# A change to a kernel

A Trainium2 kernel in Tile. Each change is traced through the code before it is run; then its result is given, and at the end why.

## The inputs

From the reference program:

~~~python
kernel_name = 'mk_cond_resid_d2_seqx_r8_66e575'
~~~

The reference program's inputs, by name, type and shape:

~~~text
x: float32 [8, 128, 512]
itok_B_0_15: int32 [8]
itok_Bx16_0_63: int32 [8, 16]
itok_B_207_1644: int32 [8]
L0_cond_weight: float32 [16, 512, 512]
L1_cond_Wq: float32 [4096, 512]
L1_cond_Wk: float32 [1024, 512]
L1_cond_Wv: float32 [1024, 512]
L1_cond_Wo: float32 [512, 4096]
L1_cond_q_norm_w: float32 [128]
L1_cond_k_norm_w: float32 [128]
L1_cond_k_cache: float32 [64, 32, 8, 128]
L1_cond_v_cache: float32 [64, 32, 8, 128]
~~~

## The kernel

This version passes the check below. Lines that stand in the diff are not repeated here, as marked.

~~~python
import math
from contextlib import ExitStack
import numpy as np
import concourse.bass as bass
import concourse.tile as tile
from concourse import mybir
from concourse.masks import make_identity
from concourse._compat import with_exitstack
FP = mybir.dt.float32
I32 = mybir.dt.int32
AF = mybir.ActivationFunctionType
ALU = mybir.AluOpType
AX = mybir.AxisListType
PSUM = bass.MemoryType.PSUM
P = 128
B = 8
S = 128
HID = 512
KC = HID // P
D = 128
HQ, HK = 32, 8
REP = HQ // HK
PAGES, PSIZE, NPP = 64, 32, 16
# ... lines 24 to 29 stand in the diff
GQ = HQ // G
THETA = 10000.0
EPS = 1e-6
SCALE = 1.0 / float(np.sqrt(D))
NEG = -1e30
TWO_PI_1 = 6.28125
TWO_PI_2 = math.floor((2 * math.pi - TWO_PI_1) * 2**20) / 2**20
TWO_PI_3 = 2 * math.pi - TWO_PI_1 - TWO_PI_2
ROUND = 1.5 * 2**23
PI_BELOW = 3.1415925
@with_exitstack
def lora_then_paged_attention(
    ctx: ExitStack,
    tc: tile.TileContext,
    x: bass.AP,
    adapter_ids: bass.AP,
    block_table: bass.AP,
    seqlens: bass.AP,
    lora_w: bass.AP,
    wq: bass.AP,
    wk: bass.AP,
    wv: bass.AP,
    wo: bass.AP,
    q_norm_w: bass.AP,
    k_norm_w: bass.AP,
    k_cache: bass.AP,
    v_cache: bass.AP,
    inv_freq: bass.AP,
# ... lines 58 to 220 stand in the diff
            nc.vector.scalar_tensor_tensor(
# ... lines 222 to 310 stand in the diff
                t[:, :, hi : hi + H2],
                SW[:, table, b, lo : lo + H2].unsqueeze(1).to_broadcast([P, heads, H2]),
                ALU.mult,
# ... lines 314 to 449 stand in the diff
    "itok_Bx16_0_63",
    "itok_B_207_1644",
    "L0_cond_weight",
    "L1_cond_Wq",
    "L1_cond_Wk",
    "L1_cond_Wv",
    "L1_cond_Wo",
    "L1_cond_q_norm_w",
    "L1_cond_k_norm_w",
    "L1_cond_k_cache",
    "L1_cond_v_cache",
]
_OUT = ((B, S, HID), "float32")
def _inv_freq():
    e = np.arange(0, D, 2, dtype=np.float32) / np.float32(D)
    power = np.power(THETA, e.astype(np.float64)).astype(np.float32)
    return np.float32(1.0) / power
def kernel(**inputs):
    import concourse.bacc as bacc
    from concourse.bass_utils import run_bass_kernel_spmd
    nc = bacc.Bacc("TRN2", target_bir_lowering=False, num_devices=1)
    arrays = {f"in_{name}_dram": np.ascontiguousarray(inputs[name]) for name in _INS}
    arrays["in_inv_freq_dram"] = _inv_freq()
    args = [
        nc.dram_tensor(name, a.shape, mybir.dt.from_np(a.dtype), kind="ExternalInput").ap()
        for name, a in arrays.items()
    ]
    shape, dtype = _OUT
    args.append(
        nc.dram_tensor("out_0_dram", shape, mybir.dt.from_np(np.dtype(dtype)), kind="ExternalOutput").ap()
    )
    with tile.TileContext(nc) as tc:
        lora_then_paged_attention(tc, *args)
    r = run_bass_kernel_spmd(nc, [arrays], core_ids=[0])
    return r.results[0]["out_0_dram"]
~~~

## The check

Each version is built for the chip and then run in the instruction-level simulator with its race detector on. The run must end, and the outputs must be finite and agree with the reference within bounds. A version can fail by a data race, a semaphore race, a deadlock, NaN or inf, wrong values, a read of memory that it has not written, or a refusal by the build. The simulator fills memory that was never written with NaN and refuses most reads of bytes that still belong to an earlier tile. Tile gives a tile its slot at its first write; tiles of one tag take their slots in the order in which the code first writes them, while other ready work may be reordered; a deadlock over slots is found when the kernel is built.

## Change 1, to the kernel above

~~~diff
--- before.py
+++ after.py
@@ -24,6 +24,9 @@
 L = NPP * PSIZE
 LC = L // P
 LA = L + S
+Q4 = P // 4
+NC = LA // P
+QK = LA // 4
 NADAPT = 16
 G = 4
 GK = HK // G
@@ -58,163 +61,213 @@
     out: bass.AP,
 ):
     nc = tc.nc
-    const = ctx.enter_context(tc.tile_pool(name="const", bufs=1))
-    wts = ctx.enter_context(tc.tile_pool(name="wts", bufs=1))
-    stage = ctx.enter_context(tc.tile_pool(name="stage", bufs=3))
-    ps_sc = ctx.enter_context(tc.tile_pool(name="ps_sc", bufs=2, space=PSUM))
-    ps_tr = ctx.enter_context(tc.tile_pool(name="ps_tr", bufs=2, space=PSUM))
-    ps_mm = ctx.enter_context(tc.tile_pool(name="ps_mm", bufs=2, space=PSUM))
+    H2 = D // 2
+    GW = GK * D
+    def pool(name, bufs=1, **kw):
+        return ctx.enter_context(tc.tile_pool(name=name, bufs=bufs, **kw))
+    const = pool("const")
+    wts = pool("wts")
+    stage = pool("stage", 6)
+    lora = pool("lora")
+    cache = pool("cache")
+    values_p = pool("values", 2)
+    work = pool("work")
+    probs = pool("probs", 3)
+    turned = pool("turned", 2)
+    pts = pool("pts", 2)
+    small = pool("small", 2)
+    xch = pool("xch", 3, space=bass.MemoryType.DRAM)
+    ps_sc = pool("ps_sc", 2, space=PSUM)
+    ps_tr = pool("ps_tr", 2, space=PSUM)
+    ps_mm = pool("ps_mm", 2, space=PSUM)
+    ctx.enter_context(tc.manual_schedule())
+    ids_i = const.tile([P, B], I32, name="ids_i")
+    nc.sync.dma_start(out=ids_i, in_=adapter_ids.partition_broadcast(P))
+    acc = [const.tile([P, HID], FP, name=f"acc_{b}") for b in range(B)]
+    x1T = [const.tile([P, KC, S], FP, name=f"x1T_{b}") for b in range(B)]
+    def load_x(b, eng=None):
+        (eng or nc.sync).dma_start(out=acc[b], in_=x[b])
+    load_x(0, nc.scalar)
+    par = const.tile([P, 1], I32, name="par")
+    nc.gpsimd.iota(par, pattern=[[0, 1]], base=0, channel_multiplier=1)
     ident = const.tile([P, P], FP, name="ident")
     make_identity(nc, ident)
-    ids_i = const.tile([P, B], I32, name="ids_i")
-    nc.sync.dma_start(out=ids_i, in_=adapter_ids.partition_broadcast(P))
+    lora_ix = const.tile([P, HID // P, B], I32, name="lora_ix")
+    for t in range(HID // P):
+        nc.vector.scalar_tensor_tensor(
+            out=lora_ix[:, t, :],
+            in0=ids_i,
+            scalar=float(HID),
+            in1=par.to_broadcast([P, B]),
+            op0=ALU.mult,
+            op1=ALU.add,
+        )
+        if t:
+            nc.vector.tensor_scalar(
+                lora_ix[:, t, :], lora_ix[:, t, :], float(t * P), None, ALU.add
+            )
+    lora_rows = lora_w.rearrange("m o i -> (m o) i")
+    def weight_rows(kind, g, n):
+        if kind == "kv":
+            src = wk if n < 2 else wv
+            lo = g * GW + (n % 2) * P
+            return src[lo : lo + P, :]
+        if kind in ("q0", "q1"):
+            lo = (g * GQ + 4 * int(kind[1])) * D + n * P
+            return wq[lo : lo + P, :]
+        half = int(kind[1])
+        lo = (g * GQ + 4 * half) * D
+        return wo[n * P : (n + 1) * P, lo : lo + 4 * D]
+    def load_raw(dst, key):
+        kind, a, n = key
+        if kind == "lora":
+            nc.gpsimd.indirect_dma_start(
+                out=dst,
+                out_offset=None,
+                in_=lora_rows,
+                in_offset=bass.IndirectOffsetOnAxis(ap=lora_ix[:, n, a : a + 1], axis=0),
+            )
+        else:
+            nc.sync.dma_start(out=dst, in_=weight_rows(kind, a, n))
+    raw = {}
+    first = {}
+    for kind, pl, tag in (("kv", turned, "tp"), ("lora", turned, "tp"), ("q0", pts, "pT"), ("q1", pts, "pT")):
+        t = pl.tile([P, 4, REP, QK], FP, tag=tag, name=f"raw_{kind}")
+        first[kind] = t.rearrange("p a r k -> p (a r k)")
+    for n in range(4):
+        raw["lora", 0, n] = first["lora"][:, n * 512 : (n + 1) * 512]
+        load_raw(raw["lora", 0, n], ("lora", 0, n))
+    for kind in ("kv", "q0", "q1"):
+        for n in range(4):
+            raw[kind, 0, n] = first[kind][:, n * 512 : (n + 1) * 512]
+    steps = [(g, b) for g in range(G) for b in range(B)]
+    last = len(steps) - 1
+    TR = 0.11
+    turns_at = {}
+    def at(i, s, early, f, n=4, key=None):
+        turns_at.setdefault((i + s // 8, s % 8), []).append((early, n * TR, f, key))
+    def weights_at(i, s, early, *key):
+        at(i, s, early, lambda: turn_weights(key), key=key)
+    for i, (g, b) in enumerate(steps):
+        at(i, 0, True, lambda i=i: turn_q(i, 1))
+        at(i, 1, True, lambda i=i: turn_kc(i, 1))
+        at(i, 2, True, lambda i=i: turn_k(i, 1), 1)
+        if i < last:
+            at(i, 5, True, lambda i=i: turn_q(i + 1, 0))
+            at(i, 6, True, lambda i=i: turn_kc(i + 1, 0))
+            at(i, 6, False, lambda i=i: turn_k(i + 1, 0), 1)
+        if g == 0 and b + 2 < B:
+            at(i, 0, True, lambda b=b: turn_x(b + 2))
+            for n in range(4):
+                weights_at(i, n, False, "lora", b + 2, n)
+            at(i, 8, True, lambda b=b: turn_x1(b + 2))
+        if b == 0:
+            lo = 0 if i == 0 else 8
+            for n in range(4):
+                weights_at(i, lo + n // 2, False, "o0", g, n)
+            for n in range(4):
+                weights_at(i, lo + 2 + n // 2, False, "o1", g, n)
+        if b == B - 2 and g + 1 < G:
+            for k, kind in enumerate(("kv", "q0", "q1")):
+                for n in range(4):
+                    weights_at(i, 3 + 2 * k + n // 2, False, kind, g + 1, n)
+    ring = [("lora", 1, n) for n in range(4)]
+    for when in sorted(turns_at):
+        turns_at[when].sort(key=lambda t: not t[0])
+        ring += [t[3] for t in turns_at[when] if t[3]]
+    ring_at = [0]
+    used, loads_due = [0], [0]
+    def load_next():
+        if ring_at[0] < len(ring):
+            key = ring[ring_at[0]]
+            ring_at[0] += 1
+            t = stage.tile([P, 512], FP, tag="st", name="st_{}_{}_{}".format(*key))
+            load_raw(t, key)
+            raw[key] = t
+    for n in range(4):
+        load_raw(raw["kv", 0, n], ("kv", 0, n))
+    wn = const.tile([P, 2, D], FP, name="wn")
+    nc.scalar.dma_start(out=wn[:, 0, :], in_=q_norm_w.partition_broadcast(P))
+    nc.scalar.dma_start(out=wn[:, 1, :], in_=k_norm_w.partition_broadcast(P))
+    ivf = const.tile([P, H2], FP, name="ivf")
+    nc.scalar.dma_start(out=ivf, in_=inv_freq.partition_broadcast(P))
+    len_i = const.tile([P, B], I32, name="len_i")
+    nc.sync.dma_start(out=len_i, in_=seqlens.partition_broadcast(P))
     bt_i = const.tile([P, B * LC, 4], I32, name="bt_i")
     nc.sync.dma_start(
         out=bt_i.rearrange("p c q -> p (c q)"),
         in_=block_table.rearrange("b n -> (b n)").partition_broadcast(P),
     )
-    len_i = const.tile([P, B], I32, name="len_i")
-    nc.sync.dma_start(out=len_i, in_=seqlens.partition_broadcast(P))
-    acc = const.tile([P, B, HID], FP, name="acc")
-    for b in range(B):
-        nc.sync.dma_start(out=acc[:, b, :], in_=x[b])
-    wn = const.tile([P, 2, D], FP, name="wn")
-    nc.scalar.dma_start(out=wn[:, 0, :], in_=q_norm_w.partition_broadcast(P))
-    nc.scalar.dma_start(out=wn[:, 1, :], in_=k_norm_w.partition_broadcast(P))
-    ivf = const.tile([P, D // 2], FP, name="ivf")
-    nc.scalar.dma_start(out=ivf, in_=inv_freq.partition_broadcast(P))
-    par = const.tile([P, 1], I32, name="par")
-    nc.gpsimd.iota(par, pattern=[[0, 1]], base=0, channel_multiplier=1)
-    lora_ix = const.tile([P, B], I32, name="lora_ix")
-    nc.vector.scalar_tensor_tensor(
-        out=lora_ix,
-        in0=ids_i,
-        scalar=float(HID // 4),
-        in1=par.to_broadcast([P, B]),
-        op0=ALU.mult,
-        op1=ALU.add,
-    )
+    for n in range(4):
+        load_raw(raw["q0", 0, n], ("q0", 0, n))
+    load_x(1)
+    for n in range(4):
+        load_raw(raw["q1", 0, n], ("q1", 0, n))
+    load_x(2)
     slot = const.tile([P, 1], I32, name="slot")
     for r in range(4):
         nc.gpsimd.iota(
             slot[32 * r : 32 * r + 32, :], pattern=[[0, 1]], base=0, channel_multiplier=G
         )
     row_ix = const.tile([P, G, B * LC], I32, name="row_ix")
-    for r in range(4):
-        rows = slice(32 * r, 32 * r + 32)
-        nc.vector.scalar_tensor_tensor(
-            out=row_ix[rows, 0, :],
-            in0=bt_i[rows, :, r],
-            scalar=float(PSIZE * G),
-            in1=slot[rows, :].to_broadcast([32, B * LC]),
-            op0=ALU.mult,
-            op1=ALU.add,
-        )
-    for g in range(1, G):
-        nc.vector.tensor_scalar(row_ix[:, g, :], row_ix[:, 0, :], float(g), None, ALU.add)
-    flip = [0]
-    def evacuate(dst, src):
-        flip[0] += 1
-        if flip[0] % 3 == 0:
-            nc.vector.tensor_copy(dst, src)
-        else:
-            nc.scalar.copy(dst, src)
-    def transposed(dst, blocks, name):
-        t = ps_tr.tile([P, 4, P], FP, tag="tr", name=name)
-        n = len(blocks)
-        for j, blk in enumerate(blocks):
-            nc.tensor.transpose(t[:, j, :], blk, ident)
-        evacuate(dst, t[:, :n, :])
-    wqT = [None]
-    wkvT = [None]
-    woT = [None]
-    def prepare_qkv(g):
-        wqT[0] = wts.tile([P, KC, GQ * D], FP, tag="wqT", name=f"wqT_{g}")
-        wkvT[0] = wts.tile([P, KC, 2 * GK * D], FP, tag="wkvT", name=f"wkvT_{g}")
-        rows_q, rows_k = GQ * D, GK * D
-        pieces = [(wq[g * rows_q + r : g * rows_q + r + 256], wqT[0], r) for r in range(0, rows_q, 256)]
-        pieces.append((wk[g * rows_k : (g + 1) * rows_k], wkvT[0], 0))
-        pieces.append((wv[g * rows_k : (g + 1) * rows_k], wkvT[0], rows_k))
-        for n, (src, dst, at) in enumerate(pieces):
-            st = stage.tile([P, 2, HID], FP, tag="st", name=f"st_{g}_{n}")
-            nc.sync.dma_start(out=st, in_=src.rearrange("(t p) k -> p t k", p=P))
-            for t in range(2):
-                transposed(
-                    dst[:, :, at + t * P : at + (t + 1) * P],
-                    [st[:, t, c * P : (c + 1) * P] for c in range(KC)],
-                    f"wt_{g}_{n}_{t}",
-                )
-    def prepare_o(g):
-        woT[0] = wts.tile([P, GQ, HID], FP, tag="woT", name=f"woT_{g}")
-        for t in range(HID // P):
-            st = stage.tile([P, GQ, D], FP, tag="st", name=f"sto_{g}_{t}")
-            nc.sync.dma_start(
-                out=st.rearrange("p h d -> p (h d)"),
-                in_=wo[t * P : (t + 1) * P, g * GQ * D : (g + 1) * GQ * D],
-            )
-            for h in range(0, GQ, 4):
-                transposed(
-                    woT[0][:, h : h + 4, t * P : (t + 1) * P],
-                    [st[:, h + j, :] for j in range(4)],
-                    f"wot_{g}_{t}_{h}",
-                )
-    x1T = const.tile([P, KC, B * S], FP, name="x1T")
-    lora_rows = lora_w.rearrange("m (p j) i -> (m p) (j i)", j=4)
-    with tc.tile_pool(name="lora", bufs=2) as lora:
-        raw = {}
-        def gather_lora(b):
-            raw[b] = lora.tile([P, 4 * HID], FP, tag="wr", name=f"wr_{b}")
-            nc.gpsimd.indirect_dma_start(
-                out=raw[b],
-                out_offset=None,
-                in_=lora_rows,
-                in_offset=bass.IndirectOffsetOnAxis(ap=lora_ix[:, b : b + 1], axis=0),
-            )
-        gather_lora(0)
-        gather_lora(1)
-        prepare_qkv(0)
-        for b in range(B):
-            xT = lora.tile([P, KC, S], FP, tag="xT", name=f"xT_{b}")
-            transposed(xT, [acc[:, b, c * P : (c + 1) * P] for c in range(KC)], f"x_{b}")
-            wr = raw[b].rearrange("p (j i) -> p j i", j=4)
-            wT = lora.tile([P, KC, HID], FP, tag="wT", name=f"wT_{b}")
-            for c in range(KC):
-                transposed(
-                    wT[:, c, :].rearrange("k (p j) -> k j p", j=4),
-                    [wr[:, j, c * P : (c + 1) * P] for j in range(4)],
-                    f"lw_{b}_{c}",
-                )
-            if b + 2 < B:
-                gather_lora(b + 2)
-            y = ps_mm.tile([P, HID], FP, tag="mm", name=f"y_{b}")
-            for c in range(KC):
-                nc.tensor.matmul(
-                    y, lhsT=xT[:, c, :], rhs=wT[:, c, :], start=(c == 0), stop=(c == KC - 1)
-                )
-            nc.vector.tensor_tensor(acc[:, b, :], y, acc[:, b, :], ALU.add)
-            transposed(
-                x1T[:, :, b * S : (b + 1) * S],
-                [acc[:, b, c * P : (c + 1) * P] for c in range(KC)],
-                f"x1_{b}",
-            )
-    H2 = D // 2
+    val_ix = const.tile([P, G, B, NC], I32, name="val_ix")
+    nc.gpsimd.memset(val_ix[96:128, 0, :, :], 0)
+    bt_v = bt_i.rearrange("p (b r) q -> p b (r q)", b=B)
+    def row_numbers():
+        for r in range(4):
+            rows = slice(32 * r, 32 * r + 32)
+            nc.vector.scalar_tensor_tensor(
+                out=row_ix[rows, 0, :],
+                in0=bt_i[rows, :, r],
+                scalar=float(PSIZE * G),
+                in1=slot[rows, :].to_broadcast([32, B * LC]),
+                op0=ALU.mult,
+                op1=ALU.add,
+            )
+        for a in range(4):
+            rows = slice(Q4 * a, Q4 * a + Q4)
+            n = min(NC, NPP - NC * a)
+            nc.vector.scalar_tensor_tensor(
+                out=val_ix[rows, 0, :, 0:n],
+                in0=bt_v[rows, :, NC * a : NC * a + n],
+                scalar=float(PSIZE * G),
+                in1=slot[rows, :].unsqueeze(2).to_broadcast([Q4, B, n]),
+                op0=ALU.mult,
+                op1=ALU.add,
+            )
+        for g in range(1, G):
+            nc.vector.tensor_scalar(row_ix[:, g, :], row_ix[:, 0, :], float(g), None, ALU.add)
+            nc.vector.tensor_scalar(
+                val_ix[:, g, :, :], val_ix[:, 0, :, :], float(g), None, ALU.add
+            )
     CW = const.tile([P, 2, B, D], FP, name="CW")
     SW = const.tile([P, 2, B, D], FP, name="SW")
     len_f = const.tile([P, B], FP, name="len_f")
-    nc.vector.tensor_copy(len_f, len_i)
-    with tc.tile_pool(name="rope", bufs=1) as rp:
-        par_f = rp.tile([P, 1], FP, name="par_f")
+    key_no = const.tile([P, L], FP, name="key_no")
+    nc.gpsimd.iota(
+        key_no, pattern=[[1, L]], base=0, channel_multiplier=0, allow_small_or_imprecise_dtypes=True
+    )
+    mhalf = const.tile([P, GQ + GK], FP, name="mhalf")
+    nc.gpsimd.memset(mhalf, -0.5)
+    masks = [const.tile([P, LA], FP, name=f"mask_{n}") for n in range(2)]
+    for m in masks:
+        nc.gpsimd.memset(m[:, L:LA], 0.0)
+    def rope_tables():
+        nc.vector.tensor_copy(len_f, len_i)
+        par_f = const.tile([P, 1], FP, name="par_f")
         nc.vector.tensor_copy(par_f, par)
-        pos = rp.tile([P, B], FP, name="pos")
+        pos = const.tile([P, B], FP, name="pos")
         nc.vector.tensor_scalar(pos, len_f, par_f, None, ALU.add)
-        ang = rp.tile([P, B, H2], FP, name="ang")
+        def temp(tag):
+            t = work.tile([P, 4, D], FP, tag=tag, name=f"rope_{tag}")
+            return t.rearrange("p h (u d) -> p (h u) d", u=2)
+        ang, turns, sin, cos = temp("q0"), temp("q1"), temp("sq"), temp("sw")
         nc.vector.tensor_tensor(
             ang,
             pos.unsqueeze(2).to_broadcast([P, B, H2]),
             ivf.unsqueeze(1).to_broadcast([P, B, H2]),
             ALU.mult,
         )
-        turns = rp.tile([P, B, H2], FP, name="turns")
         nc.vector.tensor_scalar(turns, ang, 1.0 / (2 * math.pi), ROUND, ALU.mult, ALU.add)
         nc.vector.tensor_scalar(turns, turns, ROUND, None, ALU.subtract)
         for part in (TWO_PI_1, TWO_PI_2, TWO_PI_3):
@@ -222,89 +275,124 @@
                 out=ang, in0=turns, scalar=-part, in1=ang, op0=ALU.mult, op1=ALU.add
             )
         nc.vector.tensor_scalar(ang, ang, PI_BELOW, -PI_BELOW, ALU.min, ALU.max)
-        sin = rp.tile([P, B, H2], FP, name="sin")
         nc.scalar.activation(sin, ang, AF.Sin)
-        cos = rp.tile([P, B, H2], FP, name="cos")
         nc.scalar.activation(cos, ang, AF.Abs)
         nc.vector.tensor_scalar(cos, cos, -1.0, math.pi / 2, ALU.mult, ALU.add)
         nc.scalar.activation(cos, cos, AF.Sin)
-        for n in range(2):
+        for n in (1, 0):
             w1 = wn[:, n, 0:H2].unsqueeze(1).to_broadcast([P, B, H2])
             w2 = wn[:, n, H2:D].unsqueeze(1).to_broadcast([P, B, H2])
-            nc.vector.tensor_tensor(CW[:, n, :, 0:H2], cos, w1, ALU.mult)
-            nc.vector.tensor_tensor(CW[:, n, :, H2:D], cos, w2, ALU.mult)
+            nc.gpsimd.tensor_tensor(CW[:, n, :, 0:H2], cos, w1, ALU.mult)
+            nc.gpsimd.tensor_tensor(CW[:, n, :, H2:D], cos, w2, ALU.mult)
             nc.vector.tensor_tensor(SW[:, n, :, H2:D], sin, w1, ALU.mult)
             nc.vector.tensor_tensor(SW[:, n, :, 0:H2], sin, w2, ALU.mult)
             nc.vector.tensor_scalar(SW[:, n, :, 0:H2], SW[:, n, :, 0:H2], -1.0, None, ALU.mult)
-    key_no = const.tile([P, L], FP, name="key_no")
-    nc.gpsimd.iota(
-        key_no, pattern=[[1, L]], base=0, channel_multiplier=0, allow_small_or_imprecise_dtypes=True
-    )
-    mhalf = const.tile([P, GQ + GK], FP, name="mhalf")
-    nc.vector.memset(mhalf, -0.5)
-    cache = ctx.enter_context(tc.tile_pool(name="cache", bufs=2))
-    work = ctx.enter_context(tc.tile_pool(name="work", bufs=2))
-    probs = ctx.enter_context(tc.tile_pool(name="probs", bufs=2 * REP))
-    pts = ctx.enter_context(tc.tile_pool(name="pts", bufs=4))
-    small = ctx.enter_context(tc.tile_pool(name="small", bufs=4))
-    steps = [(g, b) for g in range(G) for b in range(B)]
+    pending = []
+    UNIT = 0.86
+    def transposed(name, blocks, dsts, copy=None):
+        t = ps_tr.tile([P, 4, P], FP, tag="tr", name=name)
+        for j, blk in enumerate(blocks):
+            nc.tensor.transpose(t[:, j, :], blk, ident)
+        for dst, lo, n in dsts:
+            (copy or nc.scalar.copy)(dst, t[:, lo : lo + n, :])
+    def chunks(ap):
+        return [ap[:, c * P : (c + 1) * P] for c in range(KC)]
+    wT = {}
+    def turn_weights(key, copy=None):
+        kind, a, n = key
+        used[0] += 1
+        if n == 0:
+            if kind == "lora":
+                wT[kind] = lora.tile([P, KC, HID], FP, tag="wT", name=f"wT_{a}")
+            else:
+                wT[kind] = wts.tile([P, 4, 512], FP, tag=kind, name=f"w_{kind}_{a}")
+        transposed(
+            "wt_{}_{}_{}".format(*key),
+            chunks(raw.pop(key)),
+            [(wT[kind][:, :, n * P : (n + 1) * P], 0, 4)],
+            copy,
+        )
+    def turn_x(b, copy=None):
+        xT[b] = lora.tile([P, KC, S], FP, tag="xT", name=f"xT_{b}")
+        transposed(f"x_{b}", chunks(acc[b]), [(xT[b], 0, 4)], copy)
+    def turn_x1(b, copy=None):
+        transposed(f"x1_{b}", chunks(acc[b]), [(x1T[b], 0, 4)], copy)
+    xT = {}
+    def group(name, pieces, after):
+        y = [None]
+        def piece(k, operands):
+            if k == 0:
+                if len(pending) > 1:
+                    run(pending)
+                y[0] = ps_mm.tile([P, HID], FP, tag="mm", name=name)
+            lhsT, rhs = operands()
+            nc.tensor.matmul(y[0], lhsT=lhsT, rhs=rhs, start=(k == 0), stop=(k == len(pieces) - 1))
+            if k == len(pieces) - 1:
+                after(y[0])
+        return [(UNIT, lambda k=k, o=o: piece(k, o)) for k, o in enumerate(pieces)]
+    def add_to_acc(b, store=False):
+        def after(y):
+            def add():
+                nc.vector.tensor_tensor(acc[b], y, acc[b], ALU.add)
+                if store:
+                    nc.sync.dma_start(out=out[b], in_=acc[b])
+            pending.append(add)
+        return after
+    def lora_y(b):
+        return group(
+            f"y_{b}",
+            [lambda c=c: (xT[b][:, c, :], wT["lora"][:, c, :]) for c in range(KC)],
+            add_to_acc(b),
+        )
     k_rows = k_cache.rearrange("n s (g h) d -> (n s g) (h d)", g=G)
     v_rows = v_cache.rearrange("n s (g h) d -> (n s g) (h d)", g=G)
-    GW = GK * D
     class Step:
-        pass
+        def __init__(self):
+            self.kT, self.qT, self.q, self.pT, self.oT = {}, {}, {}, {}, {}
+            self.qs, self.nqs = {}, {}
     st = [Step() for _ in steps]
-    def gather(i):
+    def gather_k(i, c):
         g, b = steps[i]
         s = st[i]
-        s.kc = cache.tile([P, LC, GW], FP, tag="kc", name=f"kc_{i}")
-        s.vc = cache.tile([P, LC, GW], FP, tag="vc", name=f"vc_{i}")
-        for dst, src in ((s.kc, k_rows), (s.vc, v_rows)):
-            for c in range(LC):
-                at = b * LC + c
-                nc.gpsimd.indirect_dma_start(
-                    out=dst[:, c, :],
-                    out_offset=None,
-                    in_=src,
-                    in_offset=bass.IndirectOffsetOnAxis(ap=row_ix[:, g, at : at + 1], axis=0),
-                )
-        s.mask = work.tile([P, LA], FP, tag="mask", name=f"mask_{i}")
-        nc.gpsimd.memset(s.mask[:, L:LA], 0.0)
+        if c == 0:
+            s.kc = cache.tile([P, LC, GW], FP, tag="kc", name=f"kc_{i}")
+        at = b * LC + c
+        nc.gpsimd.indirect_dma_start(
+            out=s.kc[:, c, :],
+            out_offset=None,
+            in_=k_rows,
+            in_offset=bass.IndirectOffsetOnAxis(ap=row_ix[:, g, at : at + 1], axis=0),
+        )
+    def gather_v(i, c):
+        g, b = steps[i]
+        s = st[i]
+        if c == 0:
+            s.vc = values_p.tile([P, NC, GW], FP, tag="vc", name=f"vc_{i}")
+        rows = P if c == 0 else 3 * Q4
+        nc.gpsimd.indirect_dma_start(
+            out=s.vc[0:rows, c, :],
+            out_offset=None,
+            in_=v_rows,
+            in_offset=bass.IndirectOffsetOnAxis(ap=val_ix[0:rows, g, b, c : c + 1], axis=0),
+        )
+    def place_v(i):
+        s = st[i]
+        for t in range(4):
+            nc.sync.dma_start(out=s.vc[3 * Q4 : P, 1 + t, :], in_=s.v[Q4 * t : Q4 * t + Q4, :])
+    def make_mask(i):
+        b = steps[i][1]
         nc.vector.tensor_scalar(
-            s.mask[:, 0:L], key_no, len_f[:, b : b + 1], NEG, ALU.is_ge, ALU.mult
-        )
-    def project(i, n):
-        g, b = steps[i]
-        s = st[i]
-        if n == 0:
-            s.q = work.tile([P, GQ, D], FP, tag="q", name=f"q_{i}")
-            s.k = work.tile([P, GK, D], FP, tag="k", name=f"k_{i}")
-            s.v = work.tile([P, GW], FP, tag="v", name=f"v_{i}")
-            s.ss = small.tile([P, GQ + GK], FP, tag="ss", name=f"ss_{i}")
-        y = ps_mm.tile([P, HID], FP, tag="mm", name=f"pj_{i}_{n}")
-        w, at = (wqT[0], n * 512) if n < 2 else (wkvT[0], 0)
-        for c in range(KC):
-            nc.tensor.matmul(
-                y,
-                lhsT=x1T[:, c, b * S : (b + 1) * S],
-                rhs=w[:, c, at : at + 512],
-                start=(c == 0),
-                stop=(c == KC - 1),
-            )
-        if n < 2:
-            heads, dst, table = 4, s.q[:, 4 * n : 4 * n + 4, :], 0
-            ss = s.ss[:, 4 * n : 4 * n + 4]
-        else:
-            heads, dst, table = GK, s.k, 1
-            ss = s.ss[:, GQ : GQ + GK]
-            nc.scalar.copy(s.v, y[:, GW : 2 * GW])
+            masks[i % 2][:, 0:L], key_no, len_f[:, b : b + 1], NEG, ALU.is_ge, ALU.mult
+        )
+    def rotate(i, y, dst, ss, table, heads):
+        b = steps[i][1]
         t = y[:, 0 : heads * D].rearrange("p (h d) -> p h d", d=D)
-        sq = work.tile([P, 4, D], FP, tag="sq", name=f"sq_{i}_{n}")
+        sq = work.tile([P, 4, D], FP, tag="sq", name=f"sq_{i}_{table}")
         nc.scalar.activation(sq[:, 0:heads, :], t, AF.Square)
         nc.vector.tensor_tensor(
             dst, t, CW[:, table, b, :].unsqueeze(1).to_broadcast([P, heads, D]), ALU.mult
         )
-        sw = work.tile([P, 4, D], FP, tag="sw", name=f"sw_{i}_{n}")
+        sw = work.tile([P, 4, D], FP, tag="sw", name=f"sw_{i}_{table}")
         for lo, hi in ((0, H2), (H2, 0)):
             nc.vector.tensor_tensor(
                 sw[:, 0:heads, lo : lo + H2],
@@ -314,136 +402,275 @@
             )
         nc.gpsimd.tensor_tensor(dst, dst, sw[:, 0:heads, :], ALU.add)
         nc.vector.tensor_reduce(ss, sq[:, 0:heads, :], AX.X, ALU.add)
-        if n == 2:
-            s.rs = small.tile([P, GQ + GK], FP, tag="rs", name=f"rs_{i}")
-            nc.vector.tensor_scalar(s.ss, s.ss, 1.0 / D, EPS, ALU.mult, ALU.add)
-            nc.gpsimd.tensor_tensor(s.rs, s.ss, mhalf, ALU.pow)
-            s.qs = small.tile([P, GQ], FP, tag="qs", name=f"qs_{i}")
-            s.nqs = small.tile([P, GQ], FP, tag="nqs", name=f"nqs_{i}")
-            nc.vector.tensor_scalar(s.qs, s.rs[:, 0:GQ], SCALE, None, ALU.mult)
-            nc.vector.tensor_scalar(s.nqs, s.rs[:, 0:GQ], -SCALE, None, ALU.mult)
-            for j in range(GK):
-                nc.vector.tensor_scalar(
-                    s.k[:, j, :], s.k[:, j, :], s.rs[:, GQ + j : GQ + j + 1], None, ALU.mult
+    def norm_scales(i, n, width):
+        s = st[i]
+        ss = s.ss[n]
+        rs = small.tile([P, 6], FP, tag=f"rs{n}", name=f"rs_{i}_{n}")
+        nc.vector.tensor_scalar(ss[:, 0:width], ss[:, 0:width], 1.0 / D, EPS, ALU.mult, ALU.add)
+        nc.gpsimd.tensor_tensor(rs[:, 0:width], ss[:, 0:width], mhalf[:, 0:width], ALU.pow)
+        def rest():
+            s.qs[n] = small.tile([P, 4], FP, tag=f"qs{n}", name=f"qs_{i}_{n}")
+            s.nqs[n] = small.tile([P, 4], FP, tag=f"nqs{n}", name=f"nqs_{i}_{n}")
+            nc.vector.tensor_scalar(s.qs[n], rs[:, 0:4], SCALE, None, ALU.mult)
+            nc.vector.tensor_scalar(s.nqs[n], rs[:, 0:4], -SCALE, None, ALU.mult)
+            if n == 0:
+                for j in range(GK):
+                    nc.vector.tensor_scalar(
+                        s.k[:, j, :], s.k[:, j, :], rs[:, 4 + j : 5 + j], None, ALU.mult
+                    )
+        pending.append(rest)
+    def project(i, what):
+        g, b = steps[i]
+        s = st[i]
+        def after_kv(y):
+            s.k = work.tile([P, GK, D], FP, tag="k", name=f"k_{i}")
+            s.v = work.tile([P, GW], FP, tag="v", name=f"v_{i}")
+            s.ss = [
+                small.tile([P, 6], FP, tag=f"ss{n}", name=f"ss_{i}_{n}") for n in range(2)
+            ]
+            def rest():
+                nc.scalar.copy(s.v, y[:, GW : 2 * GW])
+                rotate(i, y, s.k, s.ss[0][:, 4:6], 1, GK)
+            pending.append(rest)
+        def after_q(n):
+            def after(y):
+                s.q[n] = work.tile([P, 4, D], FP, tag=f"q{n}", name=f"q_{i}_{n}")
+                def rest():
+                    rotate(i, y, s.q[n], s.ss[n][:, 0:4], 0, 4)
+                    norm_scales(i, n, 6 if n == 0 else 4)
+                pending.append(rest)
+            return after
+        after = after_kv if what == "kv" else after_q(int(what[1]))
+        return group(
+            f"pj_{i}_{what}",
+            [lambda c=c: (x1T[b][:, c, :], wT[what][:, c, :]) for c in range(KC)],
+            after,
+        )
+    def turn_kc(i, j, copy=None):
+        s = st[i]
+        s.kT[j] = work.tile([P, LA], FP, tag=f"kT{j}", name=f"kT_{i}_{j}")
+        transposed(
+            f"kct_{i}_{j}",
+            [s.kc[:, c, j * D : (j + 1) * D] for c in range(LC)],
+            [(s.kT[j][:, 0:L].rearrange("d (c p) -> d c p", p=P), 0, LC)],
+            copy,
+        )
+    def turn_k(i, j, copy=None):
+        s = st[i]
+        transposed(
+            f"kt_{i}_{j}",
+            [s.k[:, j, :]],
+            [(s.kT[j][:, L:LA].rearrange("d (c p) -> d c p", p=P), 0, 1)],
+            copy,
+        )
+    def turn_q(i, n, copy=None):
+        s = st[i]
+        s.qT[n] = work.tile([P, 4, S], FP, tag=f"qT{n}", name=f"qT_{i}_{n}")
+        transposed(f"qt_{i}_{n}", [s.q[n][:, h, :] for h in range(4)], [(s.qT[n], 0, 4)], copy)
+    def values(i, j):
+        s = st[i]
+        def operands(c):
+            pT = s.pT[j].rearrange("p b r (c q) -> p c (b r) q", c=NC)
+            return s.vc[:, c, j * D : (j + 1) * D], pT[:, c, :, :]
+        def after(o):
+            s.oT[j] = work.tile([P, REP, S], FP, tag=f"oT{j}", name=f"oT_{i}_{j}")
+            def copy():
+                nc.scalar.copy(
+                    s.oT[j].rearrange("p r (b q) -> p r b q", b=4),
+                    o.rearrange("p (b r q) -> p r b q", b=4, r=REP),
                 )
-    def transpose_step(i):
-        s = st[i]
-        s.kT = work.tile([P, GK, LA], FP, tag="kT", name=f"kT_{i}")
-        s.qT = work.tile([P, GQ, S], FP, tag="qT", name=f"qT_{i}")
-        for j in range(GK):
-            transposed(
-                s.kT[:, j, 0:L].rearrange("d (c p) -> d c p", p=P),
-                [s.kc[:, c, j * D : (j + 1) * D] for c in range(LC)],
-                f"kct_{i}_{j}",
-            )
-        for h in range(0, GQ, 4):
-            transposed(s.qT[:, h : h + 4, :], [s.q[:, h + j, :] for j in range(4)], f"qt_{i}_{h}")
-        transposed(s.kT[:, :, L:LA], [s.k[:, j, :] for j in range(GK)], f"kt_{i}")
-    def scores(i, j, fill=()):
-        s = st[i]
-        fill = list(fill)
-        mx = small.tile([P, REP], FP, tag="mx", name=f"mx_{i}_{j}")
-        nb = small.tile([P, REP], FP, tag="nb", name=f"nb_{i}_{j}")
-        sm = small.tile([P, REP], FP, tag="sm", name=f"sm_{i}_{j}")
-        rc = small.tile([P, REP], FP, tag="rc", name=f"rc_{i}_{j}")
-        pr = []
-        for r in range(REP):
-            h = j * REP + r
+            pending.append(copy)
+        return group(f"o_{i}_{j}", [lambda c=c: operands(c) for c in range(NC)], after)
+    def output(i):
+        g, b = steps[i]
+        s = st[i]
+        return group(
+            f"out_{i}",
+            [
+                lambda h=h: (s.oT[h // 4][:, h % 4, :], wT[f"o{h // 4}"][:, h % 4, :])
+                for h in range(GQ)
+            ],
+            add_to_acc(b, g == G - 1),
+        )
+    class Unit:
+        pass
+    def turn_p(u, r):
+        if r == 0:
+            u.tp = turned.tile([P, 4, REP, QK], FP, tag="tp", name=f"tp_{u.i}_{u.j}")
+        nc.vector.transpose(u.tp[:, :, r, :], u.p.pop(r).rearrange("q (a k) -> q a k", a=4))
+    def send(u):
+        u.scr = xch.tile([4, Q4, 4, REP * QK], FP, tag="xp", name=f"xp_{u.i}_{u.j}")
+        for b in range(4):
+            nc.sync.dma_start(
+                out=u.scr[:, :, b, :].rearrange("a i x -> i a x"),
+                in_=u.tp[Q4 * b : Q4 * b + Q4].rearrange("i a r k -> i a (r k)"),
+            )
+    def receive(u):
+        pT = pts.tile([P, 4, REP, QK], FP, tag="pT", name=f"pT_{u.i}_{u.j}")
+        nc.sync.dma_start(
+            out=pT.rearrange("p b r k -> p (b r k)"),
+            in_=u.scr.rearrange("a i b x -> (a i) (b x)"),
+        )
+        st[u.i].pT[u.j] = pT
+    def run(queue):
+        calls = list(queue)
+        queue.clear()
+        for f in calls:
+            f()
+    both = [0]
+    def either(dst, src):
+        both[0] += 1
+        if both[0] % 2:
+            nc.scalar.copy(dst, src)
+        else:
+            nc.vector.tensor_copy(dst, src)
+    def flush(pieces=()):
+        for _, f in pieces:
+            f()
+        while pending:
+            run(pending)
+    turn_x(0, nc.scalar.copy)
+    for n in range(4):
+        turn_weights(("kv", 0, n), nc.scalar.copy)
+    row_numbers()
+    for n in range(4):
+        turn_weights(("lora", 0, n), either)
+    for _ in range(6):
+        load_next()
+    for c in range(LC):
+        gather_k(0, c)
+    for c in range(NC):
+        gather_v(0, c)
+    for _, f in lora_y(0):
+        f()
+    for n in range(4):
+        turn_weights(("q0", 0, n), nc.scalar.copy)
+    flush()
+    turn_x1(0, nc.scalar.copy)
+    turn_x(1, nc.scalar.copy)
+    rope_tables()
+    pj = project(0, "kv")
+    flush(pj)
+    for n in range(4):
+        turn_weights(("q1", 0, n), nc.scalar.copy)
+    flush(project(0, "q0"))
+    for n in range(4):
+        turn_weights(("lora", 1, n), either)
+        load_next()
+    for _, f in lora_y(1):
+        f()
+    turn_kc(0, 0, nc.scalar.copy)
+    flush()
+    turn_x1(1, nc.scalar.copy)
+    turn_q(0, 0, nc.scalar.copy)
+    turn_k(0, 0, nc.scalar.copy)
+    flush(project(0, "q1"))
+    used[0] = 0
+    make_mask(0)
+    place_v(0)
+    prev = None
+    to_read = []
+    for i, (g, b) in enumerate(steps):
+        s = st[i]
+        main = []
+        if i:
+            main += values(i - 1, 0)
+        if i < last:
+            main += project(i + 1, "kv") + project(i + 1, "q0")
+        if i:
+            main += values(i - 1, 1)
+        if i < last:
+            main += project(i + 1, "q1")
+        if g == 0 and b + 2 < B:
+            main += lora_y(b + 2)
+        if i:
+            main += output(i - 1)
+        unit = None
+        for h in range(8):
+            j, r = h // 4, h % 4
+            if r == 0:
+                unit = Unit()
+                unit.i, unit.j, unit.p = i, j, {}
+                unit.mx, unit.nb, unit.sm, unit.rc = (
+                    small.tile([P, REP], FP, tag=t, name=f"{t}_{i}_{j}")
+                    for t in ("mx", "nb", "sm", "rc")
+                )
             sc = ps_sc.tile([P, 1024], FP, tag="sc", name=f"sc_{i}_{h}")
             for lo, hi in ((0, L), (L, LA)):
                 nc.tensor.matmul(
-                    sc[:, lo:hi], lhsT=s.qT[:, h, :], rhs=s.kT[:, j, lo:hi], start=True, stop=True
+                    sc[:, lo:hi], lhsT=s.qT[j][:, r, :], rhs=s.kT[j][:, lo:hi], start=True, stop=True
                 )
             p = probs.tile([P, LA], FP, tag="p", name=f"p_{i}_{h}")
+            unit.p[r] = p
+            one = slice(r, r + 1)
             nc.vector.tensor_tensor_reduce(
                 out=p,
                 in0=sc[:, 0:LA],
-                in1=s.mask,
+                in1=masks[i % 2],
                 scale=1.0,
                 scalar=-3.0e38,
                 op0=ALU.add,
                 op1=ALU.max,
-                accum_out=mx[:, r : r + 1],
-            )
-            nc.vector.tensor_tensor(
-                nb[:, r : r + 1], mx[:, r : r + 1], s.nqs[:, h : h + 1], ALU.mult
-            )
+                accum_out=unit.mx[:, one],
+            )
+            nc.vector.tensor_tensor(unit.nb[:, one], unit.mx[:, one], s.nqs[j][:, one], ALU.mult)
+            run(pending)
+            turns = turns_at.pop((i, h), [])
+            for early, _, f, _ in turns:
+                if early:
+                    f()
             nc.scalar.activation(
-                p,
-                p,
-                AF.Exp,
-                bias=nb[:, r : r + 1],
-                scale=s.qs[:, h : h + 1],
-                accum_out=sm[:, r : r + 1],
-            )
-            nc.vector.reciprocal(rc[:, r : r + 1], sm[:, r : r + 1])
-            nc.gpsimd.tensor_scalar(p, p, rc[:, r : r + 1], 1.0, ALU.mult, ALU.mult)
-            pr.append(p)
-            if fill:
-                fill.pop(0)()
-        for f in fill:
+                p, p, AF.Exp, bias=unit.nb[:, one], scale=s.qs[j][:, one], accum_out=unit.sm[:, one]
+            )
+            if prev is not None:
+                u, pr = prev
+                turn_p(u, pr)
+                if pr == REP - 1:
+                    send(u)
+                    to_read.append((8 * i + h, u))
+            while to_read and to_read[0][0] < 8 * i + h:
+                receive(to_read.pop(0)[1])
+            ahead = sum(c for k in range(h + 1, 8) for _, c, _, _ in turns_at.get((i, k), []))
+            mine = sum(t[1] for t in turns)
+            share = (sum(c for c, _ in main) + ahead + mine) / (8 - h) - mine
+            took = 0.0
+            while main and (h == 7 or took + main[0][0] / 2 <= share):
+                cost, f = main.pop(0)
+                f()
+                took += cost
+            for early, _, f, _ in turns:
+                if not early:
+                    f()
+            nc.vector.reciprocal(unit.rc[:, one], unit.sm[:, one])
+            nc.gpsimd.tensor_scalar(p, p, unit.rc[:, one], 1.0, ALU.mult, ALU.mult)
+            prev = (unit, r)
+            if i < last:
+                if h in (2, 3):
+                    gather_k(i + 1, 2 * h - 4)
+                    gather_k(i + 1, 2 * h - 3)
+                if h in (5, 6):
+                    gather_v(i + 1, 2 * h - 10)
+                    gather_v(i + 1, 2 * h - 9)
+                if h == 6:
+                    place_v(i + 1)
+                if h == 7:
+                    gather_v(i + 1, 4)
+                    pending.append(lambda i=i: make_mask(i + 1))
+            if g == 0 and h == 0 and b + 3 < B:
+                load_x(b + 3)
+            while loads_due[0]:
+                loads_due[0] -= 1
+                load_next()
+            loads_due[0], used[0] = used[0], 0
+    run(pending)
+    turn_p(*prev)
+    send(prev[0])
+    receive(prev[0])
+    pieces = output(last)
+    for part in (values(last, 0), pieces[0:4], values(last, 1), pieces[4:]):
+        for _, f in part:
             f()
-        s.pr = getattr(s, "pr", {})
-        s.pr[j] = pr
-    def values(i, j):
-        s = st[i]
-        if j == 0:
-            s.oT = work.tile([P, GQ, S], FP, tag="oT", name=f"oT_{i}")
-        o = ps_mm.tile([P, HID], FP, tag="mm", name=f"o_{i}_{j}")
-        pr = s.pr.pop(j)
-        n = LA // P
-        pT = {}
-        def turn(c):
-            pT[c] = pts.tile([P, REP, S], FP, tag="pT", name=f"pT_{i}_{j}_{c}")
-            transposed(pT[c], [p[:, c * P : (c + 1) * P] for p in pr], f"pt_{i}_{j}_{c}")
-        turn(0)
-        for c in range(n):
-            if c + 1 < n:
-                turn(c + 1)
-            v = s.vc[:, c, :] if c < LC else s.v
-            nc.tensor.matmul(
-                o,
-                lhsT=v[:, j * D : (j + 1) * D],
-                rhs=pT[c].rearrange("p r q -> p (r q)"),
-                start=(c == 0),
-                stop=(c == n - 1),
-            )
-        evacuate(s.oT[:, j * REP : (j + 1) * REP, :].rearrange("p r q -> p (r q)"), o)
-    def output(i):
-        g, b = steps[i]
-        y = ps_mm.tile([P, HID], FP, tag="mm", name=f"out_{i}")
-        for h in range(GQ):
-            nc.tensor.matmul(
-                y, lhsT=st[i].oT[:, h, :], rhs=woT[0][:, h, :], start=(h == 0), stop=(h == GQ - 1)
-            )
-        nc.vector.tensor_tensor(acc[:, b, :], y, acc[:, b, :], ALU.add)
-        if g == G - 1:
-            nc.sync.dma_start(out=out[b], in_=acc[:, b, :])
-        st[i] = None
-    gather(0)
-    for n in range(3):
-        project(0, n)
-    transpose_step(0)
-    scores(0, 0)
-    last = len(steps) - 1
-    for i, (g, b) in enumerate(steps):
-        fill = []
-        if i < last:
-            gather(i + 1)
-            fill = [lambda n=n: project(i + 1, n) for n in range(3)]
-        scores(i, 1, fill)
-        if i:
-            output(i - 1)
-        if b == 0:
-            prepare_o(g)
-        values(i, 0)
-        if b == B - 2 and g + 1 < G:
-            prepare_qkv(g + 1)
-        if i < last:
-            transpose_step(i + 1)
-            scores(i + 1, 0)
-        values(i, 1)
-    output(last)
+        run(pending)
 _INS = [
     "x",
     "itok_B_0_15",
~~~

### Trace

**Step 1. Hunks in order.**
- Constants: Q4 = 32, NC = 5, QK = 160 (LA = 640).
- Pools: `stage` 6, `values` 2, `probs` 3, `turned` 2, `pts` 2, `small` 2; `work`, `cache` and `lora` 1; DRAM `xch` 3; three PSUM pools of 2. `tc.manual_schedule()` is entered.
- `acc` and `x1T` become eight tiles each. `lora_ix` becomes [P, 4, B].
- First weight blocks borrow tags "tp" and "pT". Later ones pass through tag "st" in `ring` order.
- `val_ix` is new. `masks` is two constant tiles. RoPE temporaries borrow the `work` tags.
- Projection, values and output become lists of matmul pieces, with evacuations deferred in `pending`.
- Probabilities are turned by `nc.vector.transpose` and a DRAM bounce. The main loop is rewritten around (i, h).

**Step 2. Space.** Bytes per partition:
- const is about 60192: acc and x1T 32768, CW and SW 16384, masks 5120, key_no 2048, the rest small.
- wts 40960, stage 12288, lora 10240, cache 4096, values 10240.
- work: eight tags of 2048, k and v 2048, kT0 and kT1 5120, together 23552.
- probs 7680, turned 20480, pts 20480, small 12·2·32 = 768.

The sum is 210976 against about 208 KiB. It fits with about 1,850 bytes left. PSUM: sc 2·2 banks, tr 2, mm 2, eight in all.

**Step 3. Is the lora layout still right?** `lora_ix[:, t, :]` = id·512 + p + 128t, over rows `(m o)`. Block n holds output rows 128n+p. `turn_weights` puts chunk c at `[:, c, n*P:(n+1)*P]`, which is what `lora_y` contracts. It agrees.

**Step 4. Do turned probabilities match the values?** The vector engine transposes 32×32 blocks, so tp[32b+i, a, r, 32c+q] = p[32b+q, 160a+32c+i]. `send` writes scr[a, i, b, x] and `receive` reads (a i), so pT partition 32a+i, chunk c, holds key 160a+32c+i. That key lies in page 5a+c, and `bt_v[rows, :, NC * a : NC * a + n]` selects that page. For a = 3, n = 1: page 15 is gathered, and chunks 1 to 4 are keys 512 and up. `place_v` writes `s.vc[3 * Q4 : P, 1 + t, :]` from v rows 32t. Gathers for c > 0 touch rows 0 to 95 only, so every row of `vc` has one writer. The output permutation `p (b r q) -> p r b q` agrees with it. The Trainium skill does not say whether the builder takes the three-dimensional operands here.

**Step 5. Can the staging ring run dry?** Six loads, then one per turned lora-1 block, leave six blocks outstanding. Step 0 uses three at each of h = 0 to 3. End of h = 1 loads three, needed at h = 2; end of h = 2 loads three for h = 3. `raw.pop(key)` always finds its key, and the ring is built in the same early-then-late order.

**Step 6. Do single-slot tiles overlap their successors?** In a middle step main has 30 pieces of 0.86.
- Shares give cumulative counts 4, 7, 11, 15, 19, 23. kv ends at piece 9 (h = 2), q0 at 13 (h = 3), values 1 at 18 (h = 4), q1 at 22 (h = 5).
- k(i+1) is written by `run(pending)` at h = 3, after `turn_k(i, 1)` at h = 2.
- q0(i+1) is written at h = 4 and turned at h = 5. The scaling of k is done before `turn_k(i + 1, 0)` at h = 6.
- vc(i+1) is first written at the end of h = 5, after values(i-1, 1) ended at h = 4.

Step 0, with 16 pieces, gives 1, 2, 3, 5, 8: q0 ends at h = 4, its rotation runs at h = 5 before the turn. Step 6 gives 4, 8, 13, 17, so the old kv weights are finished before the new tile is written at h = 3. Step 9 gives 3, 6, 9, 13, 18, which still finishes values 1 at h = 4. No slot cycle appears.

**Step 7. PSUM mm slots.** A third group's first piece runs `pending` when it holds more than one entry, so the oldest bank has been evacuated. The tail keeps `out_31` open beside `o_31_1`: two slots, two banks.

**Step 8. Who writes each mask before its first read?** The writers are:
- `nc.gpsimd.memset(m[:, L:LA], 0.0)`, columns 512 to 639 of both masks;
- `make_mask(0)` before the loop, masks[0] columns 0 to 511;
- at h = 7, `pending.append(lambda i=i: make_mask(i + 1))`.

The last one only queues the work. Within h = 7, `run(pending)` was called before that line, and all main pieces have been issued too, so no group start can flush the queue. Iteration i = 1, h = 0 then issues in this order: the score matmuls, `nc.vector.tensor_tensor_reduce(... in1=masks[i % 2] ...)`, the nb product, and only then `run(pending)`.

So in step 1, h = 0 the reduce reads masks[1][:, 0:512] before `make_mask(1)` is emitted. Could another line have written it? `masks` is named only in the allocation, the memset, `make_mask` and this read. None supplies those columns.

Dependencies follow the traced order. The later write becomes a write after this read, so no semaphore can repair it.

**Step 9. What follows from the read?** Two masks alternate, so at i = 2, h = 0 masks[0] would hold batch 0's mask rather than batch 2's: finite and wrong. At i = 1 the 2048 bytes per partition are untouched constant-pool space, filled with NaN. Adding it gives NaN in p, then in the exponential.

**Step 10. Remaining places.** pT(i, 0) is received at h = 5 and used in the next step. pT(i, 1) is received at (i+1, 1) and used from h = 2 or later. `oT0` is rewritten after the previous `output`. `x1T` for b+2 is turned after `run(pending)` has added the lora result. These close.

**Step 11. Weighing.** The certain fault is the mask read at step 1, h = 0, ahead of its only writer, on every schedule. It is met before the stale masks of later steps could yield wrong values. NaN is its direct consequence, so a report of NaN is the near alternative. The forecast is a read of memory never written.

Verdict before the run: it reads memory that it has not written, or goes out of bounds (chance of passing: 4 in 100).

### Result

The version read memory that it had not written, or went out of bounds.

~~~text
RuntimeError: Attempt to read data for sbuf tensor mask_1_190 (id: 43) accessed memory that's partially uninitialized
~~~

## Trying a fix

Step 8 found this: `mask_1_190` is masks[1], partially uninitialized because only columns 512 to 639 were set when step i = 1 read all 640. The queued `make_mask(i + 1)` runs after that read; the repair must issue it directly at h = 7.

~~~diff
--- before.py
+++ after.py
@@ -656,5 +656,5 @@
                 if h == 7:
                     gather_v(i + 1, 4)
-                    pending.append(lambda i=i: make_mask(i + 1))
+                    make_mask(i + 1)
             if g == 0 and h == 0 and b + 3 < B:
                 load_x(b + 3)
~~~

Each mask is now written at h = 7, before the next step's first reduce, so the stale masks of step 9 vanish too. The write hits the buffer last read one step earlier, and `len_f` and `key_no` are ready. No space is added. The queue loses one entry, but `run(pending)` at h = 0 still precedes every group start. A fault later than step 1 could still be hidden; passing is likely. Chance of passing: 88 in 100.

The patched version passed the check.

The run confirms that no read meets an unwritten mask column in the simulator; the patched version was not run on a chip. The patch cures the fault and gives up just the deferral of this call behind the next step's first reduce. "the repair must issue it directly at h = 7" is too strong: any emission after the previous step's reads and before the next step's first reduce would do.

## Why change 1 failed

The deciding rule is in the code and in Tile's dependency tracking: dependencies follow the traced order, so a write emitted after the read cannot feed it. Before the change, `gather(i + 1)` filled `s.mask` whole and was called before `scores(i + 1, 0)`.

A chip would be harmed (not run): head 0 of step 1 would add leftover SBUF bytes, and from step 2 on it would take the mask of two steps earlier.

The trace in hindsight. The forecast was right, and step 8 decided it by following the queue past h = 7 to the first reduce of step 1.

The series of step 6 recount from the `share` formula: 4, 7, 11, 15, 19, 23 for a 30-piece step without extra turns, 1, 2, 3, 5, 8 for step 0, 4, 8, 13, 17 for step 6, and 3, 6, 9, 13, 18 for step 9. Steps 1 to 5 have 34 pieces, because `lora_y` is added, and the trace does not count them; i = 1 gives 3, 7, 11, 15, 20, 25, which also finishes values 1 at h = 4.

The space total of 210976 recounts. The stale masks of step 9 are absent from the patched version, whose pass also supports steps 4 and 7 in the simulator.

To carry over. When work is deferred to a queue in a software-pipelined loop, find the flush that really emits each queued write and check that it comes before the first read that needs it, especially for calls queued in the last trip of the inner loop.
